# Rescheduling the first pass of the two-level adjacency product: earlier multiply units, corner and mirror order, and a second PSUM bank for step 1's column transposes

A Trainium2 kernel in raw Bass, reviewed for correctness before it was run.

## The reference

~~~python
import numpy as np
import jax
import jax.numpy as jnp
def _softmax(x, axis=-1):
    return jax.nn.softmax(x, axis=axis)
def _gelu(x):
    return jax.nn.gelu(x, approximate=True)
def _silu(x):
    return jax.nn.silu(x)
def _sigmoid(x):
    return jax.nn.sigmoid(x)
def _layernorm(x, axis=-1, eps=1e-05):
    m = jnp.mean(x, axis=axis, keepdims=True)
    v = jnp.var(x, axis=axis, keepdims=True)
    return (x - m) / jnp.sqrt(v + eps)
def _scatter_add(tgt, idx, src, axis=0):
    return tgt.at[idx].add(src)
def _segment_sum(src, seg, n):
    return jax.ops.segment_sum(src, seg, n)
kernel_name = 'mk_adj_resnorm_d1_adj_r2_fb550d'
def setup_inputs(seed: int=0):
    np.random.seed(seed)
    _w = jnp.asarray
    def _rec_inputs():
        import jax
        import jax.numpy as jnp
        _gk = jax.random.key(seed)
        x = 7.22e-05 + 1 * jax.random.normal(jax.random.fold_in(_gk, 1), (2048, 512), jnp.float32)
        _w = (1.0 + jnp.arange(2048, dtype=jnp.float32)) ** (-0.5)
        _w = _w / _w.mean()
        _pij = jnp.clip(0.000976562 * _w[:, None] * _w[None, :], 0.0, 1.0)
        _a = jax.random.uniform(jax.random.fold_in(_gk, 2), (2048, 2048)) < _pij
        _a = jnp.logical_or(_a, jnp.swapaxes(_a, -1, -2))
        _a = jnp.logical_or(_a, jnp.eye(2048, dtype=bool))
        _af = _a.astype(jnp.float32)
        _d = jnp.maximum(_af.sum(-1), 1.0) ** (-0.5)
        _af = _af * _d[..., :, None] * _d[..., None, :]
        adj = _af
        return (x, adj)
    x, adj = _rec_inputs()
    def _L0_gnn_setup():
        import jax, jax.numpy as jnp
        import numpy as np
        N = 4096
        D = 512
        def adjacent_mat(adj):
            adj = adj + jnp.eye(adj.shape[0], dtype=adj.dtype)
            deg = jnp.sum(adj, axis=1)
            dinv = jnp.where(deg > 0, deg ** (-0.5), 0.0).astype(adj.dtype)
            return dinv[:, None] * adj * dinv[None, :]
        key = jax.random.key(seed)
        k1, k2 = jax.random.split(key)
        x = jax.random.normal(k1, (N, D), dtype=jnp.float32)
        Coefficient2 = 1e-08 * jnp.ones((N, N), dtype=jnp.float32)
        A = jax.random.uniform(k2, (N, N), dtype=jnp.float32)
        return {'x': x, 'Coefficient2': Coefficient2, 'A': A}
    _L0_gnn_all = _L0_gnn_setup()
    _L0_gnn_in = {k: v for k, v in _L0_gnn_all.items() if k in ()}
    del _L0_gnn_all
    return {'x': x, 'adj': adj}
def reference(x, adj):
    import jax
    import jax.numpy as jnp
    def _L0_gnn_ref(x, Coefficient2, A):
        import jax, jax.numpy as jnp
        import numpy as np
        N = 4096
        D = 512
        def adjacent_mat(adj):
            adj = adj + jnp.eye(adj.shape[0], dtype=adj.dtype)
            deg = jnp.sum(adj, axis=1)
            dinv = jnp.where(deg > 0, deg ** (-0.5), 0.0).astype(adj.dtype)
            return dinv[:, None] * adj * dinv[None, :]
        A_c = jax.lax.stop_gradient(A)
        adj = adjacent_mat((A_c + A_c.T) * 0.5)
        y = Coefficient2 @ adj
        y = y @ x
        return y
    x = _layernorm(x + _L0_gnn_ref(x, adj, adj), axis=-1)
    return x
_drawn_inputs = setup_inputs
def setup_inputs(seed=0):
    import zlib
    import numpy as np
    out = dict(_drawn_inputs(seed))
    spreads = {}
    factors = {}
    for name, (base, spread) in spreads.items():
        noise = np.random.default_rng([zlib.crc32(name.encode()), seed]).standard_normal(out[name].shape)
        drawn = base * np.exp(spread * noise) if base else spread * noise
        out[name] = jnp.asarray(drawn.astype(out[name].dtype))
    for name, factor in factors.items():
        out[name] = (out[name] * factor).astype(out[name].dtype)
    return out
~~~

## The kernel before

This version passed the check below.

~~~python
def build(nc, x, adj, out):
    from contextlib import ExitStack
    import concourse.bass as bass
    from concourse import mybir
    F32, F32R = mybir.dt.float32, mybir.dt.float32r
    ALU = mybir.AluOpType
    ACT = mybir.ActivationFunctionType
    AXIS = mybir.AxisListType
    P = 128
    N, D = x.shape
    NB = N // P
    G = 4
    NR = NB - G
    CB = 4
    NC = NB // CB
    S = 32
    NS = P // S
    SLOTS = 6
    KEPT = 4
    F = 4
    PANEL = NB * P * F
    LOT = G * P * F
    EPS = 1e-5
    TINY = 1e-30
    REST = [3, 2, 1] + list(range(NR - 1, G - 1, -1))
    MADE = list(range(NR, NB)) + [0] + REST
    GROUPS = [3, 0, 2, 1]
    a_rows = adj.rearrange("(b p) (n c) -> b p n c", p=P, c=P)
    a_cols = adj.rearrange("(k p) (m c) -> m p k c", p=P, c=P)
    a_strips = adj.rearrange("(m q u) (g s c) -> m s q u g c", u=NS, q=S, s=NS, c=P)
    x_rows = x.rearrange("(b p) d -> b p d", p=P)
    out_rows = out.rearrange("(b p) d -> b p d", p=P)
    ctx = ExitStack()
    with ctx:
        place = [1152]
        def at(name, shape, dt, offset):
            return nc.alloc_sbuf_tensor_at(name, shape, dt, offset=offset)
        def room(size):
            offset = place[0]
            place[0] += -(-size // 32) * 32
            return offset
        def sb(name, shape, dt):
            size = F
            for n in shape[1:]:
                size *= n
            return at(name, shape, dt, room(size))
        def sem(name):
            return ctx.enter_context(nc.semaphore(name))
        u_hi = sb("u_hi", [P, NB, D], F32R)
        u_lo_at = room(NB * D * F)
        u_lo = at("u_lo", [P, NB, D], F32R, u_lo_at)
        u_x = at("u_x", [P, NB, D], F32, u_lo_at)
        store_at = room((NR - 1) * PANEL)
        store = at("store", [P, NR - 1, NB, P], F32, store_at)
        store_lo = at("store_lo", [P, NR - 1, NB, P], F32R, store_at)
        w_hi_at = room(2 * PANEL)
        w_hi = at("w_hi", [P, 2, NB, P], F32R, w_hi_at)
        early_at = place[0]
        col_slots = [sb(f"col_slot{j}", [P, NB - 2 - j, P], F32) for j in range(3)]
        c0_at = room(PANEL)
        c0 = at("c0", [P, NB, P], F32, c0_at)
        c0_lo = at("c0_lo", [P, NB, P], F32R, c0_at)
        col_acc = sb("col_acc", [P, NB - 1, P], F32)
        lots_at = room(KEPT * 2 * LOT)
        lots_s, lots_r = [[at(f"lots_{name}{j}", [P, n, 2, G, P], dt, where) for j, (n, where) in
                           enumerate(((KEPT, lots_at), (SLOTS - KEPT, w_hi_at + PANEL)))]
                          for name, dt in (("s", F32), ("r", F32R))]
        w_next = at("w_next", [P, NB, P], F32R, early_at)
        x_res = at("x_res", [P, 2, D], F32, early_at)
        y_out = at("y_out", [P, 2, D], F32, early_at + 2 * D * F)
        z3_at = early_at + PANEL
        z0_at = z3_at + 2 * CB * D * F
        z_raw_at = z0_at + 2 * CB * D * F
        z_raw = at("z_raw", [P, 2, 2, D], F32R, z_raw_at)
        assert z_raw_at + 2 * 2 * D * F <= place[0]
        def panel_at(p):
            return store_at + (p - 1) * PANEL
        z = {g: at(f"z{g}", [P, 2, CB, D], F32R, where) for g, where in
             ((3, z3_at), (0, z0_at), (2, panel_at(2)), (1, panel_at(10)))}
        strips = [at(f"strips{j}", [P, NS, NC, P], F32, panel_at(p)) for j, p in enumerate((1, 9))]
        turned = [at(f"turned{j}", [P, NB, P], F32, panel_at(p)) for j, p in enumerate((8, 7))]
        w2_lo = [at(f"w2_lo{j}", [P, NB, P], F32R, panel_at(p)) for j, p in enumerate((6, 5))]
        ident = sb("ident", [P, P], F32)
        ident2 = sb("ident2", [P, P], F32)
        ones = sb("ones", [P, 1], F32)
        mhalf = sb("mhalf", [P, 1], F32)
        part_sum = sb("part_sum", [P, NB, 5], F32)
        row_sum = sb("row_sum", [P, NB], F32)
        deg = sb("deg", [P, NB], F32)
        deg_pos = sb("deg_pos", [P, NB], F32)
        deg_safe = sb("deg_safe", [P, NB], F32)
        deg_pow = sb("deg_pow", [P, NB], F32)
        dinv = sb("dinv", [P, NB], F32)
        dinv_half = sb("dinv_half", [P, NB], F32)
        stats = sb("stats", [P, 2, 6], F32)
        mean_var = sb("mean_var", [P, 2, 2], F32)
        var_eps = sb("var_eps", [P, 2], F32)
        rstd = sb("rstd", [P, 2], F32)
        ps = ctx.enter_context(nc.psum_tensor("ps", [P, 8, CB * P], F32))
        acc_last = [ps[:, m] for m in range(G)]
        acc_first = ps[:, G]
        csum = ps[:, G + 1]
        tp = [ps[:, n].rearrange("p (b c) -> p b c", c=P) for n in (G + 2, G + 3)]
        parked = [ps[:, m].rearrange("p (b c) -> p b c", c=P) for m in range(G)]
        acc_rest = [ps[:, G + 3], csum, ps[:, G + 2], ps[:, 0]]
        acc2 = [ps[:, 1], ps[:, 2]]
        s_const = sem("constants_made")
        s_ident = sem("ident_made")
        s_in = [sem(f"step_loaded{k}") for k in range(NB)]
        s_in0 = [sem(f"step0_half_loaded{h}") for h in range(2)]
        s_x = [sem(f"x_loaded{k}") for k in range(NB)]
        s_tc = sem("cols_transposed")
        s_add = sem("row_chunk_added")
        s_c0 = sem("col0_chunk_added")
        s_d0 = sem("col0_diag_added")
        s_diag = sem("store_diag_added")
        s_diagl = sem("lot_diag_added")
        s_tm = sem("row_mirrored_in_psum")
        s_mir = sem("mirror_stored")
        s_mhi = sem("corner_hi_ready")
        s_mlo = sem("corner_lo_ready")
        s_near = sem("next_col_acc_made")
        s_ca = sem("last_col_acc_made")
        s_cb = sem("col_acc_made")
        s_ones = sem("col_sum_in_psum")
        s_rsum = sem("row_summed")
        s_deg = sem("deg_made")
        s_safe = sem("deg_safe_made")
        s_pos = sem("deg_pos_made")
        s_pow = sem("deg_pow_made")
        s_dinv = sem("dinv_made")
        s_dhalf = sem("dinv_half_made")
        s_uh = sem("u_hi_ready")
        s_ul = sem("u_lo_ready")
        s_whi = sem("lot_hi_ready")
        s_wlo = sem("lot_lo_ready")
        s_p0hi = sem("panel0_hi_ready")
        s_p0lo = sem("panel0_lo_ready")
        s_prod = sem("step_multiplied")
        s_hi = sem("rest_hi_ready")
        s_lo = sem("rest_lo_ready")
        s_mm = sem("rest_panel_done")
        s_zh = sem("z_hi_ready")
        s_zl = sem("z_lo_ready")
        s_zstrip = [sem(f"z_in_strips{j}") for j in range(2)]
        s_row2 = [sem(f"strips_loaded{j}") for j in range(2)]
        s_at = sem("strips_turned")
        s_hi2 = sem("hi2_ready")
        s_lo2 = sem("lo2_ready")
        s_mm2 = sem("panel2_done")
        s_xres = [sem(f"xres_loaded{j}") for j in range(2)]
        s_res = sem("residual_added")
        s_stat = sem("stats_made")
        s_var = sem("var_made")
        s_veps = sem("var_eps_made")
        s_rstd = sem("rstd_made")
        s_y = sem("y_normalised")
        s_out = [sem(f"out_stored{j}") for j in range(2)]
        block = ctx.enter_context(nc.Block())
        def slot_of(k):
            return KEPT + k if k < SLOTS - KEPT else k % KEPT
        def lot(k, lots, part):
            j = slot_of(k)
            return lots[0][:, j, part] if j < KEPT else lots[1][:, j - KEPT, part]
        def lot_sum(k):
            return lot(k, lots_s, 0)
        def lot_lo(k):
            return lot(k, lots_r, 0)
        def lot_hi(k):
            return lot(k, lots_r, 1)
        def row(k, b0, b1):
            if b1 == 1:
                return c0[:, 0:1]
            if b0 >= NR:
                return lot_sum(k)[:, b0 - NR:b1 - NR]
            return store[:, b0 - 1:b1 - 1, k]
        def col(k, b0, b1):
            return c0[:, b0:b1] if k == 0 else col_slots[(k - 1) % 3][:, b0 - k - 1:b1 - k - 1]
        def chunks_of(k):
            if k == 0:
                return [(0, 1), (1, 5), (5, 9), (9, NR), (NR, NB)]
            return [(b, min(b + CB, NR)) for b in range(k, NR, CB)] + [(max(k, NR), NB)]
        def chunk_at(k):
            return sum(len(chunks_of(j)) for j in range(k))
        def mirrors_of(k):
            return [(i, max(b0, k + 1), b1) for i, (b0, b1) in enumerate(chunks_of(k)) if b1 > k + 1]
        def mirror_at(k):
            return sum(len(mirrors_of(j)) for j in range(1, min(k, NR)))
        MIRRORS = mirror_at(NR)
        FIRST = chunks_of(0)[1:]
        FIRST = [(0, FIRST[0][1])] + FIRST[1:]
        def first_group(k):
            return next(n for n, (b0, b1) in enumerate(FIRST) if b0 <= k < b1)
        def near_chunk(k):
            return chunk_at(k) + next(i for i, (b0, b1) in enumerate(chunks_of(k)) if b0 <= k + 1 < b1) + 1
        def last_part(k):
            return (max(k + 2, NR), NB) if k + 2 < NB else None
        def main_part(k):
            return (k + 2, NR) if k + 2 < NR else None
        def last_parts(k):
            return sum(last_part(j) is not None for j in range(k))
        def main_parts(k):
            return sum(main_part(j) is not None for j in range(k))
        def hi_of(n):
            return w_next if n == 1 else w_hi[:, (n + 1) % 2 if n == 0 else n % 2]
        def w_hi2(j):
            return w_hi[:, 1 - j]
        def place_of(m):
            return S * (m % CB), m // CB
        def z_before(n):
            return 64 * (n // 2)
        @block.sync
        def _(sp):
            def load_first():
                h = 9
                sp.dma_start(c0[:, 1:h], a_cols[0, :, 1:h]).then_inc(s_in0[0], 16)
                sp.dma_start(c0[:, 0:1], a_rows[0, :, 0:1]).then_inc(s_in0[0], 16)
                sp.dma_start(store[:, 0:h - 1, 0], a_rows[0, :, 1:h]).then_inc(s_in0[0], 16)
                sp.dma_start(c0[:, h:NB], a_cols[0, :, h:NB]).then_inc(s_in0[1], 16)
                sp.dma_start(store[:, h - 1:NR - 1, 0], a_rows[0, :, h:NR]).then_inc(s_in0[1], 16)
                sp.dma_start(lot_sum(0), a_rows[0, :, NR:NB]).then_inc(s_in0[1], 16)
                sp.dma_start(u_x[:, 0], x_rows[0]).then_inc(s_x[0], 16)
            def load_step(k):
                if k < NR:
                    sp.dma_start(store[:, k - 1:NR - 1, k], a_rows[k, :, k:NR]).then_inc(s_in[k], 16)
                if k < NB - 1:
                    if k > 3:
                        sp.wait_ge(s_tc, chunk_at(k - 2))
                    sp.dma_start(col(k, k + 1, NB), a_cols[k, :, k + 1:NB]).then_inc(s_in[k], 16)
                if k >= SLOTS:
                    sp.wait_ge(s_prod, k - KEPT + 1)
                b = max(k, NR)
                sp.dma_start(lot_sum(k)[:, b - NR:G], a_rows[k, :, b:NB]).then_inc(s_in[k], 16)
                sp.dma_start(u_x[:, k], x_rows[k]).then_inc(s_x[k], 16)
            def z_to_strips(n):
                part, g = place_of(MADE[n])
                sp.wait_ge(s_zl, n + 1)
                for t in (0, 2, 1, 3):
                    sp.dma_start(z[g][part:part + S, :, t].bitcast(F32),
                                 z_raw[S * t:S * t + S, n % 2].bitcast(F32)).then_inc(s_zstrip[n % 2], 16)
            def load_strips(q, j):
                for s in (0, 2, 1, 3):
                    sp.dma_start(strips[j][S * s:S * s + S], a_strips[q, s]).then_inc(s_row2[j], 16)
            load_first()
            for k in range(1, NB):
                load_step(k)
            for n in range(NB):
                z_to_strips(n)
                if n == 7:
                    sp.wait_ge(s_mm, 3)
                    load_strips(0, 0)
                if n == 10:
                    sp.wait_ge(s_mm, 6)
                    load_strips(1, 1)
                if n == 12:
                    for j in range(2):
                        sp.dma_start(x_res[:, j], x_rows[j]).then_inc(s_xres[j], 16)
            def next_panel(q, j):
                sp.wait_ge(s_at, NC * (q + 1))
                load_strips(q + 2, j)
                sp.wait_ge(s_res, q + 1)
                sp.dma_start(x_res[:, j], x_rows[q + 2]).then_inc(s_xres[j], 16)
                store_out(q, j)
            def store_out(q, j):
                sp.wait_ge(s_y, q + 1)
                sp.dma_start(out_rows[q], y_out[:, j]).then_inc(s_out[j], 16)
            with sp.Fori(0, NB // 2 - 1) as i:
                for j in range(2):
                    next_panel(2 * i + j, j)
            for j in range(2):
                store_out(NB - 2 + j, j)
            for j in range(2):
                sp.wait_ge(s_out[j], 16 * (NB // 2))
        @block.gpsimd
        def _(pool):
            nc.gpsimd.memset(ones[:], 1.0).then_inc(s_const, 1)
            nc.gpsimd.memset(ident[:], 0.0).then_inc(s_const, 1)
            nc.gpsimd.memset(ident2[:], 0.0).then_inc(s_const, 1)
            nc.gpsimd.memset(mhalf[:], -0.5).then_inc(s_const, 1)
            nc.gpsimd.memset(col_acc[:], 0.0).then_inc(s_const, 1)
            pool.wait_ge(s_const, 5)
            for t, v in ((ident, 1.0), (ident2, 2.0)):
                nc.gpsimd.affine_select(out=t[:], in_=t[:], compare_op=ALU.not_equal, fill=v, base=0,
                                        pattern=[[-1, P]], channel_multiplier=1).then_inc(s_ident, 1)
            pool.wait_ge(s_ident, 2)
            def accumulate(k, b0, b1, signal):
                nc.gpsimd.tensor_tensor(col_acc[:, b0 - 1:b1 - 1], col_acc[:, b0 - 1:b1 - 1], row(k, b0, b1),
                                        ALU.add).then_inc(signal, 1)
            def invert_root(k):
                pool.wait_ge(s_safe, k + 1)
                nc.gpsimd.tensor_tensor(deg_pow[:, k:k + 1], deg_safe[:, k:k + 1], mhalf[:],
                                        ALU.pow).then_inc(s_pow, 1)
                pool.wait_ge(s_pow, k + 1)
                pool.wait_ge(s_pos, k + 1)
                nc.gpsimd.tensor_tensor(dinv[:, k:k + 1], deg_pow[:, k:k + 1], deg_pos[:, k:k + 1],
                                        ALU.mult).then_inc(s_dinv, 1)
            for k in range(NB):
                if k < NB - 1:
                    if k >= 1:
                        pool.wait_ge(s_ca, last_parts(k))
                        pool.wait_ge(s_cb, main_parts(k))
                    pool.wait_ge(s_add, near_chunk(k))
                    accumulate(k, k + 1, k + 2, s_near)
                if last_part(k):
                    pool.wait_ge(s_add, chunk_at(k + 1))
                    accumulate(k, *last_part(k), s_ca)
                invert_root(k)
                if main_part(k):
                    accumulate(k, *main_part(k), s_cb)
                if 1 <= k < NR:
                    diag = store[:, k - 1, k]
                    nc.gpsimd.tensor_tensor(diag, diag, ident2[:], ALU.add).then_inc(s_diag, 1)
            def rstd_of(q, j):
                pool.wait_ge(s_veps, q + 1)
                nc.gpsimd.tensor_tensor(rstd[:, j:j + 1], var_eps[:, j:j + 1], mhalf[:], ALU.pow).then_inc(s_rstd, 1)
            with pool.Fori(0, NB // 2) as i:
                for j in range(2):
                    rstd_of(2 * i + j, j)
        @block.tensor
        def _(pe):
            def passes(out_, hi, lo, mov_hi, mov_lo, first, last):
                nc.tensor.matmul(out_, hi, mov_hi, start=first, stop=False)
                nc.tensor.matmul(out_, hi, mov_lo, start=False, stop=False)
                return nc.tensor.matmul(out_, lo, mov_hi, start=False, stop=last)
            def first_step():
                for i, (b0, b1) in enumerate(chunks_of(0)):
                    if i in (0, 3):
                        pe.wait_ge(s_in0[i // 3], 48)
                    if i >= 2:
                        pe.wait_ge(s_add, i - 1)
                    for b in range(b0, b1):
                        if i:
                            nc.tensor.transpose(parked[i - 1][:, b - b0], row(0, b, b + 1)[:, 0], ident[:])
                    for b in range(b0, b1):
                        last = nc.tensor.transpose(tp[i % 2][:, b - b0], c0[:, b], ident[:])
                    last.then_inc(s_tc, 1)
            def transpose_cols(k, i, b0, b1):
                pe.wait_ge(s_add, chunk_at(k) + i)
                if k > NR + 1:
                    pe.wait_ge(s_mlo, k - 1 - NR)
                for b in range(b0, b1):
                    src = row(k, b, b + 1) if b == k else col(k, b, b + 1)
                    last = nc.tensor.transpose(tp[0][:, b - b0], src[:, 0], ident[:])
                last.then_inc(s_tc, 1)
            def mirror(k, n, i, b0, b1):
                pe.wait_ge(s_add, chunk_at(k) + i + 1)
                if n:
                    pe.wait_ge(s_mir, n)
                for b in range(b0, b1):
                    last = nc.tensor.transpose(tp[1][:, b - b0], row(k, b, b + 1)[:, 0], ident[:])
                last.then_inc(s_tm, 1)
            def mirror_corner(k):
                pe.wait_ge(s_diagl, k - NR + 1)
                pe.wait_ge(s_add, chunk_at(k + 2))
                for b in range(k + 1, NB):
                    last = nc.tensor.transpose(tp[0][:, b - k - 1], row(k, b, b + 1)[:, 0], ident[:])
                last.then_inc(s_tm, 1)
            def col_sums(k):
                pe.wait_ge(s_near, k)
                pe.wait_ge(s_deg, k)
                nc.tensor.matmul(csum[:, k:k + 1], col_acc[:, k - 1], ones[:], start=True, stop=True).then_inc(s_ones, 1)
            def multiply_unit(k, m):
                if m == 0:
                    pe.wait_ge(s_ul, k + 1)
                    pe.wait_ge(s_wlo, k + 1)
                    if k == 0:
                        pe.wait_ge(s_c0, len(FIRST))
                    if k > NR:
                        pe.wait_ge(s_mlo, k - NR)
                if m < G:
                    last = passes(acc_last[m], lot_hi(k)[:, m], lot_lo(k)[:, m], u_hi[:, k], u_lo[:, k],
                                  k == 0, k == NB - 1)
                else:
                    pe.wait_ge(s_p0lo, first_group(k) + 1)
                    last = passes(acc_first, w_hi[:, 0, k], c0_lo[:, k], u_hi[:, k], u_lo[:, k],
                                  k == 0, k == NB - 1)
                    last.then_inc(s_prod, 1)
            def multiply_rest(n, tiles):
                p = REST[n]
                for t in tiles:
                    if n == 0 and t == 0:
                        pe.wait_ge(s_mir, MIRRORS)
                    if t % CB == 0:
                        pe.wait_ge(s_lo, NC * n + t // CB + 1)
                    last = passes(acc_rest[n % 4], hi_of(n)[:, t], store_lo[:, p - 1, t], u_hi[:, t], u_lo[:, t],
                                  t == 0, t == NB - 1)
                if t == NB - 1:
                    last.then_inc(s_mm, 1)
            pe.wait_ge(s_ident, 2)
            first_step()
            for k in range(1, NB):
                cols_left = list(enumerate(chunks_of(k)))
                mirrors_left = [(mirror_at(k - 1) + n, m) for n, m in enumerate(mirrors_of(k - 1))] if 2 <= k <= NR else []
                units_left = list(range(G + 1)) if k >= 2 else []
                pe.wait_ge(s_in[k], 16 * ((k < NR) + (k < NB - 1) + 1))
                summed = False
                while cols_left or mirrors_left or units_left:
                    if cols_left:
                        i, (b0, b1) = cols_left.pop(0)
                        transpose_cols(k, i, b0, b1)
                    if mirrors_left:
                        n, (i, b0, b1) = mirrors_left.pop(0)
                        mirror(k - 1, n, i, b0, b1)
                    if units_left:
                        multiply_unit(k - 2, units_left.pop(0))
                    if not summed:
                        col_sums(k)
                        summed = True
                if k > NR:
                    multiply_rest(0, range(CB * (k - NR - 1), CB * (k - NR)))
                    mirror_corner(k - 1)
            for m in range(G + 1):
                multiply_unit(NB - 2, m)
            multiply_rest(0, range(CB * (NB - NR - 1), NB - 2))
            for m in range(G + 1):
                multiply_unit(NB - 1, m)
            multiply_rest(0, range(NB - 2, NB))
            for n in range(1, len(REST)):
                if n == 2:
                    pe.wait_ge(s_mlo, G - 1)
                elif n > 2:
                    pe.wait_ge(s_zl, n + 2 if n > 3 else 1)
                multiply_rest(n, range(NB))
            def multiply2(q, j, ready=lambda i: None):
                for i, g in enumerate(GROUPS):
                    ready(i)
                    pe.wait_ge(s_lo2, NC * q + i + 1)
                    for t in range(CB):
                        last = passes(acc2[j], w_hi2(j)[:, CB * g + t], w2_lo[j][:, CB * g + t],
                                      z[g][:, 0, t], z[g][:, 1, t],
                                      i == 0 and t == 0, i == NC - 1 and t == CB - 1)
                last.then_inc(s_mm2, 1)
            def z_ready(i):
                for j in range(2):
                    pe.wait_ge(s_zstrip[j], 128 * (i + 1))
            multiply2(0, 0, z_ready)
            multiply2(1, 1)
            with pe.Fori(1, NB // 2) as i:
                for j in range(2):
                    q = 2 * i + j
                    pe.wait_ge(s_res, q - 1)
                    multiply2(q, j)
        @block.scalar
        def _(act):
            def lot_high(k):
                if k < NR:
                    act.wait_ge(s_add, chunk_at(k + 1))
                else:
                    act.wait_ge(s_diagl, k - NR + 1)
                b = max(k, NR) - NR
                nc.scalar.activation(lot_hi(k)[:, b:G], lot_sum(k)[:, b:G], ACT.Copy).then_inc(s_whi, 1)
            def store_mirrors(k):
                for n, (i, b0, b1) in enumerate(mirrors_of(k)):
                    act.wait_ge(s_tm, mirror_at(k) + n + 1)
                    nc.scalar.activation(store[:, k - 1, b0:b1], tp[1][:, 0:b1 - b0], ACT.Copy).then_inc(s_mir, 1)
            def corner_high(k):
                act.wait_ge(s_tm, MIRRORS + k - NR + 1)
                act.wait_ge(s_prod, NB - KEPT)
                j = slot_of(k + 1)
                nc.scalar.activation(lots_r[0][:, j:j + NB - 1 - k, 1, k - NR], tp[0][:, 0:NB - 1 - k],
                                     ACT.Copy).then_inc(s_mhi, 1)
            def first_high(n):
                act.wait_ge(s_c0, n + 1)
                if n == 0:
                    act.wait_ge(s_d0, 1)
                b0, b1 = FIRST[n]
                nc.scalar.activation(w_hi[:, 0, b0:b1], c0[:, b0:b1], ACT.Copy).then_inc(s_p0hi, 1)
            def u_high(k):
                act.wait_ge(s_x[k], 16)
                act.wait_ge(s_dinv, k + 1)
                nc.scalar.activation(u_hi[:, k], u_x[:, k], ACT.Copy, scale=dinv[:, k:k + 1]).then_inc(s_uh, 1)
            def rest_high(n, cs=range(NC)):
                if n == 0:
                    act.wait_ge(s_prod, SLOTS - KEPT)
                elif n == 1:
                    act.wait_ge(s_tc, chunk_at(NB))
                elif n == 2:
                    act.wait_ge(s_prod, NB)
                else:
                    act.wait_ge(s_mm, n - 1 if n > 3 else 1)
                act.wait_ge(s_mir, mirror_at(REST[0] + 1) if n == 0 else MIRRORS)
                act.wait_ge(s_diag, REST[0] if n == 0 else NR - 1)
                for c in cs:
                    nc.scalar.activation(hi_of(n)[:, CB * c:CB * c + CB], store[:, REST[n] - 1, CB * c:CB * c + CB],
                                         ACT.Copy).then_inc(s_hi, 1)
            def z_high(n, src):
                m = MADE[n]
                if n >= 2:
                    act.wait_ge(s_zstrip[n % 2], z_before(n))
                nc.scalar.activation(z_raw[:, n % 2, 0], src, ACT.Copy, scale=dinv_half[:, m:m + 1]).then_inc(s_zh, 1)
            def z_rest(n):
                act.wait_ge(s_mm, n + 1)
                z_high(G + 1 + n, acc_rest[n % 4])
            for k in range(NB):
                if 1 <= k - 1 < NR:
                    store_mirrors(k - 1)
                if k >= 1:
                    u_high(k - 1)
                if k > NR:
                    corner_high(k - 1)
                lot_high(k)
                if k < len(FIRST):
                    first_high(k)
                if NR - NC <= k < NR:
                    rest_high(0, range(k - NR + NC, k - NR + NC + 1))
            u_high(NB - 1)
            rest_high(1)
            act.wait_ge(s_prod, NB)
            act.wait_ge(s_dhalf, 1)
            z_high(0, acc_last[0])
            z_high(1, acc_last[1])
            rest_high(2)
            z_high(2, acc_last[2])
            z_high(3, acc_last[3])
            z_high(4, acc_first)
            z_rest(0)
            rest_high(3)
            z_rest(1)
            for n in range(2, len(REST) - 2):
                z_rest(n)
                rest_high(n + 2)
            def high2(q, j):
                act.wait_ge(s_mm2, q - 1)
                high2_chunks(q, j)
            def high2_chunks(q, j):
                for i, g in enumerate(GROUPS):
                    act.wait_ge(s_at, NC * q + i + 1)
                    nc.scalar.activation(w_hi2(j)[:, CB * g:CB * g + CB], turned[j][:, CB * g:CB * g + CB],
                                         ACT.Copy).then_inc(s_hi2, 1)
            z_rest(len(REST) - 2)
            high2_chunks(0, 0)
            z_rest(len(REST) - 1)
            high2_chunks(1, 1)
            with act.Fori(1, NB // 2) as i:
                for j in range(2):
                    high2(2 * i + j, j)
        @block.vector
        def _(dve):
            def add_chunk(k, i, b0, b1):
                dve.wait_ge(s_tc, chunk_at(k) + i + 1)
                w = row(k, b0, b1)
                bank = tp[i % 2 if k == 0 else 0]
                nc.vector.scalar_tensor_tensor(w, bank[:, 0:b1 - b0], 1.0, w, ALU.mult, ALU.add,
                                               accum_out=part_sum[:, k, i:i + 1]).then_inc(s_add, 1)
            def degrees(k):
                n = len(chunks_of(k))
                dve.wait_ge(s_add, chunk_at(k + 1))
                if n > 1:
                    nc.vector.tensor_reduce(row_sum[:, k:k + 1], part_sum[:, k, 0:n], AXIS.X, ALU.add).then_inc(s_rsum, 1)
                else:
                    nc.vector.tensor_scalar(row_sum[:, k:k + 1], part_sum[:, k, 0:1], 1.0, None, ALU.mult).then_inc(s_rsum, 1)
                dve.wait_ge(s_rsum, k + 1)
                if k == 0:
                    nc.vector.tensor_scalar(deg[:, 0:1], row_sum[:, 0:1], 0.5, None, ALU.mult).then_inc(s_deg, 1)
                else:
                    dve.wait_ge(s_ones, k)
                    nc.vector.tensor_scalar(deg[:, k:k + 1], csum[:, k:k + 1], row_sum[:, k:k + 1], 0.5, ALU.add,
                                            ALU.mult).then_inc(s_deg, 1)
                dve.wait_ge(s_deg, k + 1)
                nc.vector.tensor_scalar(deg_safe[:, k:k + 1], deg[:, k:k + 1], 1.0, TINY, ALU.add,
                                        ALU.max).then_inc(s_safe, 1)
                nc.vector.tensor_scalar(deg_pos[:, k:k + 1], deg[:, k:k + 1], -1.0, None, ALU.is_gt).then_inc(s_pos, 1)
            def add_col0(n):
                b0, b1 = chunks_of(0)[n + 1]
                nc.vector.tensor_tensor(c0[:, b0:b1], parked[n][:, 0:b1 - b0], c0[:, b0:b1], ALU.add).then_inc(s_c0, 1)
            def first_low(n):
                dve.wait_ge(s_p0hi, n + 1)
                b0, b1 = FIRST[n]
                nc.vector.tensor_tensor(c0_lo[:, b0:b1], c0[:, b0:b1], w_hi[:, 0, b0:b1], ALU.subtract).then_inc(s_p0lo, 1)
            def lot_low(k):
                dve.wait_ge(s_whi, k + 1)
                dve.wait_ge(s_ca, last_parts(k + 1))
                dve.wait_ge(s_near, min(k + 1, NB - 1))
                if 1 <= k < NR:
                    dve.wait_ge(s_tm, mirror_at(k + 1))
                elif NR <= k < NB - 1:
                    dve.wait_ge(s_tm, MIRRORS + k - NR + 1)
                b = max(k, NR) - NR
                nc.vector.tensor_tensor(lot_lo(k)[:, b:G], lot_sum(k)[:, b:G], lot_hi(k)[:, b:G],
                                        ALU.subtract).then_inc(s_wlo, 1)
            def corner_low(k):
                dve.wait_ge(s_mhi, k - NR + 1)
                j = slot_of(k + 1)
                slots = slice(j, j + NB - 1 - k)
                nc.vector.tensor_tensor(lots_r[0][:, slots, 0, k - NR], tp[0][:, 0:NB - 1 - k],
                                        lots_r[0][:, slots, 1, k - NR], ALU.subtract).then_inc(s_mlo, 1)
            def u_low(k):
                dve.wait_ge(s_uh, k + 1)
                nc.vector.scalar_tensor_tensor(u_lo[:, k], u_x[:, k], dinv[:, k:k + 1], u_hi[:, k],
                                               ALU.mult, ALU.subtract).then_inc(s_ul, 1)
            def rest_low(n, cs=range(NC)):
                dve.wait_ge(s_cb, main_parts(REST[0] if n == 0 else NB))
                dve.wait_ge(s_near, REST[0] if n == 0 else NB - 1)
                for c in cs:
                    dve.wait_ge(s_hi, NC * n + c + 1)
                    tiles = slice(CB * c, CB * c + CB)
                    nc.vector.tensor_tensor(store_lo[:, REST[n] - 1, tiles], store[:, REST[n] - 1, tiles],
                                            hi_of(n)[:, tiles], ALU.subtract).then_inc(s_lo, 1)
            def z_low(n, src):
                m = MADE[n]
                dve.wait_ge(s_zh, n + 1)
                nc.vector.scalar_tensor_tensor(z_raw[:, n % 2, 1], src, dinv_half[:, m:m + 1], z_raw[:, n % 2, 0],
                                               ALU.mult, ALU.subtract).then_inc(s_zl, 1)
            dve.wait_ge(s_ident, 2)
            for k in range(NB):
                for i, (b0, b1) in enumerate(chunks_of(k)):
                    add_chunk(k, i, b0, b1)
                degrees(k)
                if k == 0:
                    nc.vector.tensor_tensor(c0[:, 0], c0[:, 0], ident2[:], ALU.add).then_inc(s_d0, 1)
                    for n in range(len(FIRST)):
                        add_col0(n)
                if k >= NR:
                    diag = lot_sum(k)[:, k - NR]
                    nc.vector.tensor_tensor(diag, diag, ident2[:], ALU.add).then_inc(s_diagl, 1)
                if k > NR:
                    corner_low(k - 1)
                if k >= 1:
                    lot_low(k - 1)
                    u_low(k - 1)
                    if k - 1 < len(FIRST):
                        first_low(k - 1)
                if NR - NC <= k < NR:
                    rest_low(0, range(k - NR + NC, k - NR + NC + 1))
            lot_low(NB - 1)
            u_low(NB - 1)
            nc.vector.tensor_scalar(dinv_half[:], dinv[:], 0.5, None, ALU.mult).then_inc(s_dhalf, 1)
            rest_low(1)
            z_low(0, acc_last[0])
            z_low(1, acc_last[1])
            rest_low(2)
            z_low(2, acc_last[2])
            z_low(3, acc_last[3])
            z_low(4, acc_first)
            def z_rest(n):
                z_low(G + 1 + n, acc_rest[n % 4])
            def turn(q, i, j):
                g = GROUPS[i]
                nc.vector.transpose(turned[j][:, CB * g:CB * g + CB].rearrange("p t (q u) -> p u t q", u=NS),
                                    strips[j][:, :, g].rearrange("p u (t b) -> p u t b", b=S)).then_inc(s_at, 1)
            def low2(q, i, j):
                dve.wait_ge(s_hi2, NC * q + i + 1)
                tiles = slice(CB * GROUPS[i], CB * GROUPS[i] + CB)
                nc.vector.tensor_tensor(w2_lo[j][:, tiles], turned[j][:, tiles], w_hi2(j)[:, tiles],
                                        ALU.subtract).then_inc(s_lo2, 1)
            z_rest(0)
            rest_low(3)
            z_rest(1)
            for n in range(2, len(REST) - 2):
                z_rest(n)
                rest_low(n + 2)
                if n >= len(REST) - 4:
                    q = n - (len(REST) - 4)
                    dve.wait_ge(s_row2[q], 64)
                    dve.wait_ge(s_mm, n + 1)
                    for i in range(NC):
                        turn(q, i, q)
            z_rest(len(REST) - 2)
            for i in range(NC):
                low2(0, i, 0)
            z_rest(len(REST) - 1)
            for i in range(NC):
                low2(1, i, 1)
            def panel2(q, i, j):
                dve.wait_ge(s_row2[j], 64 * i + 64)
                dve.wait_ge(s_lo2, NC * (q - 1))
                turn(q, 0, j)
                dve.wait_ge(s_mm2, q - 1)
                for c in range(1, NC):
                    turn(q, c, j)
                    low2(q, c - 1, j)
                low2(q, NC - 1, j)
            def finish(q, i, j, again):
                dve.wait_ge(s_xres[j], 16 * i + 16)
                if again:
                    dve.wait_ge(s_out[j], 16 * i)
                dve.wait_ge(s_mm2, q + 1)
                nc.vector.tensor_tensor(y_out[:, j], acc2[j], x_res[:, j], ALU.add).then_inc(s_res, 1)
                dve.wait_ge(s_res, q + 1)
                nc.vector.bn_stats(stats[:, j], y_out[:, j]).then_inc(s_stat, 1)
                dve.wait_ge(s_ident, 2)
                dve.wait_ge(s_stat, q + 1)
                nc.vector.bn_aggr(mean_var[:, j], stats[:, j]).then_inc(s_var, 1)
                dve.wait_ge(s_var, q + 1)
                nc.vector.tensor_scalar(var_eps[:, j:j + 1], mean_var[:, j, 1:2], EPS, None,
                                        ALU.add).then_inc(s_veps, 1)
                dve.wait_ge(s_rstd, q + 1)
                nc.vector.tensor_scalar(y_out[:, j], y_out[:, j], mean_var[:, j, 0:1], rstd[:, j:j + 1],
                                        ALU.subtract, ALU.mult).then_inc(s_y, 1)
            finish(0, 0, 0, False)
            panel2(2, 1, 0)
            finish(1, 0, 1, False)
            with dve.Fori(1, NB // 2 - 1) as i:
                for j in range(2):
                    q = 2 * i + j
                    panel2(q + 1, i + j, 1 - j)
                    finish(q, i, j, True)
            panel2(NB - 1, NB // 2 - 1, 1)
            finish(NB - 2, NB // 2 - 1, 0, True)
            finish(NB - 1, NB // 2 - 1, 1, True)
def kernel(x, adj):
    import numpy as np
    import concourse.bacc as bacc
    from concourse import mybir
    from concourse.bass_utils import run_bass_kernel_spmd
    nc = bacc.Bacc("TRN2", target_bir_lowering=False, num_devices=1, dynamic_dma_scratch_size=1024)
    arrays = {"x": np.ascontiguousarray(x), "adj": np.ascontiguousarray(adj)}
    aps = [nc.dram_tensor(n, a.shape, mybir.dt.float32, kind="ExternalInput").ap() for n, a in arrays.items()]
    out = nc.dram_tensor("out", arrays["x"].shape, mybir.dt.float32, kind="ExternalOutput").ap()
    build(nc, *aps, out)
    return run_bass_kernel_spmd(nc, [arrays], core_ids=[0]).results[0]["out"]
~~~

## The change

The change tightens the software pipeline of the first pass. Multiply units of step k-1 now begin in step k, as `done_by` lays out. The last mirror of each row goes first, so that its lot can be split sooner. `lot_low` and `u_low` move in between the chunk adds, and `invert_root` moves ahead of the bulk accumulation. In step 1, where no mirror uses the second transpose bank, the column transposes alternate over both banks so that TensorE can run one chunk ahead of VectorE.

~~~diff
--- before.py
+++ after.py
@@ -182,9 +182,10 @@
             return [(b, min(b + CB, NR)) for b in range(k, NR, CB)] + [(max(k, NR), NB)]
         def chunk_at(k):
             return sum(len(chunks_of(j)) for j in range(k))
         def mirrors_of(k):
-            return [(i, max(b0, k + 1), b1) for i, (b0, b1) in enumerate(chunks_of(k)) if b1 > k + 1]
+            parts = [(i, max(b0, k + 1), b1) for i, (b0, b1) in enumerate(chunks_of(k)) if b1 > k + 1]
+            return parts[-1:] + parts[:-1]
         def mirror_at(k):
             return sum(len(mirrors_of(j)) for j in range(1, min(k, NR)))
         MIRRORS = mirror_at(NR)
         FIRST = chunks_of(0)[1:]
@@ -200,8 +201,14 @@
         def last_parts(k):
             return sum(last_part(j) is not None for j in range(k))
         def main_parts(k):
             return sum(main_part(j) is not None for j in range(k))
+        def done_by(k):
+            if k < 2 or k >= NR:
+                return (G + 1) * max(k, 0)
+            return (G + 1) * k - 3
+        def bank_of(k, i):
+            return i % 2 if k < 2 else 0
         def hi_of(n):
             return w_next if n == 1 else w_hi[:, (n + 1) % 2 if n == 0 else n % 2]
         def w_hi2(j):
             return w_hi[:, 1 - j]
@@ -300,12 +307,11 @@
                         pool.wait_ge(s_ca, last_parts(k))
                         pool.wait_ge(s_cb, main_parts(k))
                     pool.wait_ge(s_add, near_chunk(k))
                     accumulate(k, k + 1, k + 2, s_near)
+                invert_root(k)
                 if last_part(k):
-                    pool.wait_ge(s_add, chunk_at(k + 1))
                     accumulate(k, *last_part(k), s_ca)
-                invert_root(k)
                 if main_part(k):
                     accumulate(k, *main_part(k), s_cb)
                 if 1 <= k < NR:
                     diag = store[:, k - 1, k]
@@ -334,14 +340,14 @@
                     for b in range(b0, b1):
                         last = nc.tensor.transpose(tp[i % 2][:, b - b0], c0[:, b], ident[:])
                     last.then_inc(s_tc, 1)
             def transpose_cols(k, i, b0, b1):
-                pe.wait_ge(s_add, chunk_at(k) + i)
+                pe.wait_ge(s_add, chunk_at(k) + i - (k == 1 and i > 0))
                 if k > NR + 1:
                     pe.wait_ge(s_mlo, k - 1 - NR)
                 for b in range(b0, b1):
                     src = row(k, b, b + 1) if b == k else col(k, b, b + 1)
-                    last = nc.tensor.transpose(tp[0][:, b - b0], src[:, 0], ident[:])
+                    last = nc.tensor.transpose(tp[bank_of(k, i)][:, b - b0], src[:, 0], ident[:])
                 last.then_inc(s_tc, 1)
             def mirror(k, n, i, b0, b1):
                 pe.wait_ge(s_add, chunk_at(k) + i + 1)
                 if n:
@@ -387,35 +393,35 @@
                 if t == NB - 1:
                     last.then_inc(s_mm, 1)
             pe.wait_ge(s_ident, 2)
             first_step()
+            units = [(j, m) for j in range(NB) for m in range(G + 1)]
             for k in range(1, NB):
                 cols_left = list(enumerate(chunks_of(k)))
                 mirrors_left = [(mirror_at(k - 1) + n, m) for n, m in enumerate(mirrors_of(k - 1))] if 2 <= k <= NR else []
-                units_left = list(range(G + 1)) if k >= 2 else []
+                units_left = units[done_by(k - 1):done_by(k)]
                 pe.wait_ge(s_in[k], 16 * ((k < NR) + (k < NB - 1) + 1))
-                summed = False
+                first = True
                 while cols_left or mirrors_left or units_left:
                     if cols_left:
                         i, (b0, b1) = cols_left.pop(0)
                         transpose_cols(k, i, b0, b1)
                     if mirrors_left:
                         n, (i, b0, b1) = mirrors_left.pop(0)
                         mirror(k - 1, n, i, b0, b1)
-                    if units_left:
-                        multiply_unit(k - 2, units_left.pop(0))
-                    if not summed:
+                    if units_left and (units_left[0][0] < k - 1 or k > NR or not cols_left and not mirrors_left):
+                        multiply_unit(*units_left.pop(0))
+                    if first:
                         col_sums(k)
-                        summed = True
+                        if k > NR:
+                            mirror_corner(k - 1)
+                        first = False
                 if k > NR:
                     multiply_rest(0, range(CB * (k - NR - 1), CB * (k - NR)))
-                    mirror_corner(k - 1)
-            for m in range(G + 1):
-                multiply_unit(NB - 2, m)
-            multiply_rest(0, range(CB * (NB - NR - 1), NB - 2))
-            for m in range(G + 1):
-                multiply_unit(NB - 1, m)
-            multiply_rest(0, range(NB - 2, NB))
+            multiply_rest(0, range(CB * (NB - NR - 1), NB - 1))
+            for unit in units[done_by(NB - 1):]:
+                multiply_unit(*unit)
+            multiply_rest(0, range(NB - 1, NB))
             for n in range(1, len(REST)):
                 if n == 2:
                     pe.wait_ge(s_mlo, G - 1)
                 elif n > 2:
@@ -448,10 +454,10 @@
                 else:
                     act.wait_ge(s_diagl, k - NR + 1)
                 b = max(k, NR) - NR
                 nc.scalar.activation(lot_hi(k)[:, b:G], lot_sum(k)[:, b:G], ACT.Copy).then_inc(s_whi, 1)
-            def store_mirrors(k):
-                for n, (i, b0, b1) in enumerate(mirrors_of(k)):
+            def store_mirrors(k, n0, n1):
+                for n, (i, b0, b1) in list(enumerate(mirrors_of(k)))[n0:n1]:
                     act.wait_ge(s_tm, mirror_at(k) + n + 1)
                     nc.scalar.activation(store[:, k - 1, b0:b1], tp[1][:, 0:b1 - b0], ACT.Copy).then_inc(s_mir, 1)
             def corner_high(k):
                 act.wait_ge(s_tm, MIRRORS + k - NR + 1)
@@ -492,19 +498,22 @@
                 act.wait_ge(s_mm, n + 1)
                 z_high(G + 1 + n, acc_rest[n % 4])
             for k in range(NB):
                 if 1 <= k - 1 < NR:
-                    store_mirrors(k - 1)
-                if k >= 1:
+                    store_mirrors(k - 1, 0, 1)
+                if 1 <= k <= NR:
                     u_high(k - 1)
+                if 1 <= k - 1 < NR:
+                    store_mirrors(k - 1, 1, NC)
                 if k > NR:
                     corner_high(k - 1)
                 lot_high(k)
+                if k >= NR:
+                    u_high(k)
                 if k < len(FIRST):
                     first_high(k)
                 if NR - NC <= k < NR:
                     rest_high(0, range(k - NR + NC, k - NR + NC + 1))
-            u_high(NB - 1)
             rest_high(1)
             act.wait_ge(s_prod, NB)
             act.wait_ge(s_dhalf, 1)
             z_high(0, acc_last[0])
@@ -602,10 +611,15 @@
                 nc.vector.scalar_tensor_tensor(z_raw[:, n % 2, 1], src, dinv_half[:, m:m + 1], z_raw[:, n % 2, 0],
                                                ALU.mult, ALU.subtract).then_inc(s_zl, 1)
             dve.wait_ge(s_ident, 2)
             for k in range(NB):
+                n = len(chunks_of(k))
                 for i, (b0, b1) in enumerate(chunks_of(k)):
                     add_chunk(k, i, b0, b1)
+                    if 1 <= k < NR and i == min(1, n - 2):
+                        lot_low(k - 1)
+                    if 1 <= k < NR and i == min(2, n - 2):
+                        u_low(k - 1)
                 degrees(k)
                 if k == 0:
                     nc.vector.tensor_tensor(c0[:, 0], c0[:, 0], ident2[:], ALU.add).then_inc(s_d0, 1)
                     for n in range(len(FIRST)):
@@ -614,17 +628,19 @@
                     diag = lot_sum(k)[:, k - NR]
                     nc.vector.tensor_tensor(diag, diag, ident2[:], ALU.add).then_inc(s_diagl, 1)
                 if k > NR:
                     corner_low(k - 1)
-                if k >= 1:
+                if k >= NR:
                     lot_low(k - 1)
+                if k == NR:
                     u_low(k - 1)
-                    if k - 1 < len(FIRST):
-                        first_low(k - 1)
+                if k >= NR:
+                    u_low(k)
+                if 1 <= k <= len(FIRST):
+                    first_low(k - 1)
                 if NR - NC <= k < NR:
                     rest_low(0, range(k - NR + NC, k - NR + NC + 1))
             lot_low(NB - 1)
-            u_low(NB - 1)
             nc.vector.tensor_scalar(dinv_half[:], dinv[:], 0.5, None, ALU.mult).then_inc(s_dhalf, 1)
             rest_low(1)
             z_low(0, acc_last[0])
             z_low(1, acc_last[1])
~~~

## The check

The check is the build for the chip, then a run in the instruction-level simulator with its race detector on. The run must end, and the outputs must be finite and agree with the reference within bounds. The ways it can end:

A. it passes
B. a data race: two accesses to the same memory (SBUF, PSUM or DRAM) that nothing orders, a PSUM bank conflict among them
C. a semaphore race: a wait that different increments can meet, or an increment or clear that is not ordered with a wait and can change what the wait sees
D. deadlock or hang: instructions wait on each other for ever, whether the build finds the cycle, the simulator stops, or the run times out
E. NaN or inf turns up in an output or on the way
F. wrong values: finite, but they differ from the reference by more than the check allows
G. a read of memory that was never written or still holds another tile's data, or an access out of bounds
H. the build refuses the kernel: no space, an operand or instruction that the hardware rules do not allow, or a check of the builder such as low-precision accumulation
I. the chip stops the program with an error

## The review, before the run

**Counts.** NB=16 and NR=12. `chunk_at` gives 0, 5, 9, 13, 17 for k=0..4. `mirrors_of(1)` has four entries, so `mirror_at(2)` is 4.

**Transpose banks in step 1 (least trusted).** TensorE now writes `tp[bank_of(k, i)]`, and `bank_of(1, i)` is `i % 2`. Chunks 0 to 3 of step 1 therefore land in `tp[0]`, `tp[1]`, `tp[0]`, `tp[1]`. The reader is `add_chunk`, which the diff does not touch: `bank = tp[i % 2 if k == 0 else 0]`. For k=1 it always reads `tp[0]`.

The guard was loosened at the same time to `pe.wait_ge(s_add, chunk_at(k) + i - (k == 1 and i > 0))`:
- Chunk 1 waits for `s_add` >= 5 and writes `tp[1]`.
- Chunk 2 waits for `s_add` >= 6 and writes `tp[0]`.
- `s_add` = 6 means only that `add_chunk(1, 0)` has finished.
- `add_chunk(1, 1)` waits for `s_tc` >= 7, which is chunk 1's transposes, and then reads four tiles of `tp[0]`.

Nothing orders that read with TensorE's write of chunk 2 into the same bank. The end of `add_chunk(1, 0)` releases chunk 2, and `s_tc` >= 7 releases the read, so they can also overlap in time. This is a VectorE read against a TensorE write on one PSUM bank and the same partitions, the collision the Trainium skill's PSUM page describes.

Without the race, the values would still be wrong. Chunk 1 would add chunk 0's transposes, and chunk 3 would add chunk 2's plus a stale tile.

**Mirror wait in `lot_low`.** A second fault lies one step later. VectorE now calls `lot_low(1)` after chunk 1 of step 2. That function still has `dve.wait_ge(s_tm, mirror_at(k + 1))`, so it needs `s_tm` >= 4, meaning all four mirrors of row 1. TensorE issues one column chunk and then one mirror per trip. The fourth mirror follows `transpose_cols(2, 3)`, which waits for `s_add` >= 12. VectorE has reached 11 and adds chunk 2 only after `lot_low(1)`. TensorE holds at `s_add` 12 and VectorE at `s_tm` 4, so neither moves. Putting the lot mirror first would allow a wait of `mirror_at(k) + 1`, but the wait was not changed. The run reaches this only after step 1's race.

**Checked and found safe**
- Pool drops `s_add >= chunk_at(k + 1)` before `last_part`. `invert_root(k)` now runs first and waits for `s_safe`, which VectorE raises in `degrees(k)` after that same `s_add` count.
- Step 1's multiply units (0,0) to (0,4) run after all its column chunks. `s_wlo` and `s_ul` come from `lot_low(0)` and `u_low(0)`, which need no mirror. `s_c0` >= 4 protects the parked banks 0 to 3.
- Unit (0,4) needs `s_p0lo` >= 1, raised by `first_low(0)` after `degrees(1)`. `degrees(1)` needs `col_sums(1)`, which is issued before the units.
- `done_by` gives 0, 5, 7, 12, …, 52, 60, 65, 70, 75, and the tail takes 75 to 80. Every unit is issued once and in order.
- ScalarE's split `store_mirrors(k - 1, 0, 1)` and `(1, NC)` covers every mirror once, in the same reordered list TensorE uses.
- Step 2's mirrors into `tp[1]` follow step 1's writes on the same engine, and no reader of that bank is pending.
- Shapes, dtypes and allocation are unchanged, so the build has nothing new to refuse.

**What shows first.** The unordered bank access in step 1 comes before the step 2 stall, so a detector that works as instructions run stops there. If races were reported only after a completed run, the stall would be seen instead.

A 2%, B 66%, C 2%, D 26%, E 0.5%, F 2%, G 1%, H 0.3%, I 0.2%

Forecast: B

## The result

The version failed with a data race.

~~~text
PsumBankConflict: PSUM bank conflict (core 0): DVE READ(ps) and the earlier PE WRITE(ps) both use PSUM bank 6, partitions 0-31, and nothing orders them: the earlier instruction is PE instruction #43 and engine DVE is only synchronized with PE instructions through #40. Two engines may not access one 2048-byte PSUM bank within the same 32-partition quadrant at the same time, reads included and whether or not their bytes overlap (here partitions 0-127 on PE and 0-127 on DVE): the bank is one single-ported RAM per partition and the hardware does not arbitrate. On trn2 the NEFF runs to completion and NRT reports TRAINIUM_NC_ERROR_TYPE_PSUM_COLLISION (NRT_EXEC_COMPLETED_WITH_ERR, code 1004), a colliding read can return corrupted data and a colliding Activation or DVE write is mostly dropped; measured for every pairing of a PE write, an Activation read or write and a DVE read or write in one block, clean across quadrants and across banks. Order the two with a semaphore wait, or put them on different banks. (neuron-cc's scheduler fences such pairs, in a pass concourse does not run; Tile serializes the accesses to each PSUM bank.)
Prior Instruction I-625 :  PE Matmult out=[dt.float32@ps_set+3328:[[4096, 128], [1, 128]]] in=[dt.float32@ident_79_set:[[128, 128], [1, 128]], dt.float32@col_slot0_55_set+1152:[[1792, 128], [1, 128]]] start_tensor_calc=True stop_tensor_calc=True is_transpose=True tile_size=(128, 128) tile_position=(0, 0)  update:S[cols_transposed]++1
Current Instruction I-2509 : DVE TensorScalarPtr wait:S[cols_transposed]>=7 out=[dt.float32@store_52_set+8320:[[22528, 128], [2048, 4], [1, 128]], dt.float32@part_sum_83_set+6:[[80, 128], [1, 1]]] in=[dt.float32@ps_set+3072:[[4096, 128], [1, 512]], 1, dt.float32@store_52_set+8320:[[22528, 128], [2048, 4], [1, 128]]] op0=AluOpType.mult reverse0=False op1=AluOpType.add reverse1=False apply_transpose=False is_tensor_scalar_addr=False is_scalar_tensor_tensor=True is_tensor_tensor_scan=False negate_second_output=False  update:S[row_chunk_added]++1
~~~

## The repair

A later version passed the same check. Against the failing version:

~~~diff
--- before.py
+++ after.py
@@ -400,7 +400,15 @@
                 mirrors_left = [(mirror_at(k - 1) + n, m) for n, m in enumerate(mirrors_of(k - 1))] if 2 <= k <= NR else []
                 units_left = units[done_by(k - 1):done_by(k)]
                 pe.wait_ge(s_in[k], 16 * ((k < NR) + (k < NB - 1) + 1))
-                first = True
+                if k > NR:
+                    t = CB * (k - NR - 1)
+                    cols_left = []
+                    transpose_cols(k, 0, *chunks_of(k)[0])
+                    col_sums(k)
+                    multiply_rest(0, [t])
+                    mirror_corner(k - 1)
+                    multiply_rest(0, range(t + 1, t + CB))
+                first = k <= NR
                 while cols_left or mirrors_left or units_left:
                     if cols_left:
                         i, (b0, b1) = cols_left.pop(0)
@@ -408,15 +416,11 @@
                     if mirrors_left:
                         n, (i, b0, b1) = mirrors_left.pop(0)
                         mirror(k - 1, n, i, b0, b1)
-                    if units_left and (units_left[0][0] < k - 1 or k > NR or not cols_left and not mirrors_left):
+                    if units_left and (units_left[0][0] < k - 1 or not cols_left and not mirrors_left):
                         multiply_unit(*units_left.pop(0))
                     if first:
                         col_sums(k)
-                        if k > NR:
-                            mirror_corner(k - 1)
                         first = False
-                if k > NR:
-                    multiply_rest(0, range(CB * (k - NR - 1), CB * (k - NR)))
             multiply_rest(0, range(CB * (NB - NR - 1), NB - 1))
             for unit in units[done_by(NB - 1):]:
                 multiply_unit(*unit)
@@ -548,7 +552,7 @@
             def add_chunk(k, i, b0, b1):
                 dve.wait_ge(s_tc, chunk_at(k) + i + 1)
                 w = row(k, b0, b1)
-                bank = tp[i % 2 if k == 0 else 0]
+                bank = tp[bank_of(k, i)]
                 nc.vector.scalar_tensor_tensor(w, bank[:, 0:b1 - b0], 1.0, w, ALU.mult, ALU.add,
                                                accum_out=part_sum[:, k, i:i + 1]).then_inc(s_add, 1)
             def degrees(k):
@@ -581,7 +585,7 @@
                 dve.wait_ge(s_ca, last_parts(k + 1))
                 dve.wait_ge(s_near, min(k + 1, NB - 1))
                 if 1 <= k < NR:
-                    dve.wait_ge(s_tm, mirror_at(k + 1))
+                    dve.wait_ge(s_tm, mirror_at(k) + 1)
                 elif NR <= k < NB - 1:
                     dve.wait_ge(s_tm, MIRRORS + k - NR + 1)
                 b = max(k, NR) - NR
~~~

## Which parts matter

Each of these was run through the same check:

- the repair without its part at lines 411 to 411 (from `if units_left and (units_left[0][0] < k - 1 or k > NR or not cols_left`) of the failing version: passed the check
- only the part of the repair at lines 551 to 551 (from `bank = tp[i % 2 if k == 0 else 0]`) of the failing version: deadlocked ("DeadlockException: Deadlock detected! / simulate(): machine quiescent with 23 timeline(s) still parked — deadlock: /   core 0 I-124: parked on SemWait { wait: SyncWait { sync_type: semaphore, id: 136, ant_name: Some("cols_transposed"), wait_mode: sem_ge_imm, wait_value: Some(13), wait_reg: None }, receive_overhead_ns: 0 }")
- the repair without its part at lines 403 to 403 (from `first = True`) of the failing version: deadlocked ("DeadlockException: Deadlock detected! / simulate(): machine quiescent with 17 timeline(s) still parked — deadlock: /   core 0 I-1187: parked on DeviceAcquire { device: Engine { engine: PE, component: WAIT_STAGE }, role: OTHER, parts: DeviceParts { mask: 65535, mode: 0 } }")
- the repair without its part at lines 584 to 584 (from `dve.wait_ge(s_tm, mirror_at(k + 1))`) of the failing version: deadlocked ("DeadlockException: Deadlock detected! / simulate(): machine quiescent with 23 timeline(s) still parked — deadlock: /   core 0 I-124: parked on SemWait { wait: SyncWait { sync_type: semaphore, id: 136, ant_name: Some("cols_transposed"), wait_mode: sem_ge_imm, wait_value: Some(13), wait_reg: None }, receive_overhead_ns: 0 }")
- only the part of the repair at lines 403 to 403 (from `first = True`) of the failing version: failed with a data race, as before
- only the part of the repair at lines 411 to 411 (from `if units_left and (units_left[0][0] < k - 1 or k > NR or not cols_left`) of the failing version: failed with a data race, as before

## Why

**The race.** The change lets TensorE write step 1's column chunks into alternating banks: `transpose_cols` uses `tp[bank_of(k, i)]`, and `bank_of` gives `i % 2` for k < 2. The guard is loosened with it, to `chunk_at(k) + i - (k == 1 and i > 0)`. The reader keeps `bank = tp[i % 2 if k == 0 else 0]`, so for k = 1 it always reads `tp[0]`, which is PSUM bank 6.

The message counts out to these two accesses:
- VectorE waits for `cols_transposed` >= 7 = `chunk_at(1)` + 1 + 1, and its accumulator is `part_sum` element 6 = 5·1 + 1. That is `add_chunk(1, 1)`. It reads 512 columns from 3072 = 6·512, so bank 6.
- TensorE wrote column 3328, tile 2 of bank 6, from `col_slot0` offset 1152 = 9·128. That is b = 11, the last tile of step 1's chunk 2, (9, 12).
- `first_step` issues 31 transposes. Chunk 0 brings the count to 35, `col_sums(1)` is #36, chunk 1 ends at #40 and chunk 2 at #43. VectorE's wait covers chunk 1 only, hence "only synchronized with PE instructions through #40".

Chunk 2 needs only `s_add` >= 6, the end of `add_chunk(1, 0)`. Nothing holds it back until `add_chunk(1, 1)` has read bank 6.

**The cure for the race** is `bank = tp[bank_of(k, i)]`. Chunk 1 is now read from bank 7, where it was written. Chunk 2 waits for bank 6's last reader (`s_add` 6), and chunk 3 for bank 7's (7). This also corrects the data, since chunk 1 would otherwise add whatever bank 6 holds, chunk 0's or chunk 2's transposes. With only this part the run got past the race and deadlocked. With only 403 or only 411 the race stayed.

**First hidden deadlock.** VectorE's code order in step 2 is adds 0 and 1 (`s_add` = 11), `lot_low(1)`, then add 2. TensorE's order is columns 2, its third mirror (`s_tm` = 3), columns 3, then its fourth mirror. `lot_low(1)` waits for `s_tm` >= `mirror_at(2)` = 4, behind columns 3, which wait for `s_add` >= 12, behind `lot_low(1)`. Waiting for `mirror_at(k) + 1` is sound because the only mirror that reads the lot is now first. The repair without this line deadlocked with the same printed wait as the run of 551 alone. That wait, `cols_transposed` >= 13, fits the sync queue's `chunk_at(k - 2)` at k = 5, a bystander.

**Second hidden deadlock.** At k = 13 the failing TensorE order is `transpose_cols(13, 0)`, `multiply_unit(12, 0)`, `col_sums(13)`, `mirror_corner(12)`. VectorE's is `add_chunk(13, 0)`, `degrees(13)`, `corner_low(12)`, `lot_low(12)`. The unit waits for `s_wlo` >= 13 from `lot_low(12)`. Ahead of that, `degrees(13)` waits for `s_ones` >= 13 from `col_sums(13)`, which stands behind the unit. The block at 403 puts `col_sums` and `mirror_corner` before the units. The repair without it deadlocked.

**No effect:** the edit at 411. In the repair, `cols_left` and `mirrors_left` are empty for k > NR, so the dropped `k > NR` term is redundant. The repair without it passed.

**Not settled.** The 403 deadlock message names only TensorE's wait stage, so the cycle at k = 13 comes from the code. The listing does not say whether the removed `if k > NR` blocks stayed removed in that run. By the code the unit precedes `col_sums(13)` either way. Parts 551 and 584 together without the rest were not run, nor was 584 alone.

## On a chip

Yes: the Trainium skill's PSUM page says that a TensorE write and a VectorE read on one bank and quadrant at once raise `PSUM_COLLISION` and mostly corrupt the read, and by the code chunk 1 would add the wrong transposes, chunk 0's or chunk 2's, even without a collision. The semaphore cycle in step 2 would then stall the kernel; this rests on the code and on the simulator's deadlock runs.

## The review in hindsight

The forecast was right, and the deciding step was comparing `tp[bank_of(k, i)]` in the writer with the untouched `tp[i % 2 if k == 0 else 0]` in the reader, then counting what `s_add` = 6 proves. The message shows the very pair it named: `add_chunk(1, 1)` against chunk 2 in bank 6. It also found the step 2 stall in `lot_low`, which the deadlocks of the run of 551 alone and of the repair without 584 bear out, and the race was reported first, as it said.

There is one real gap. "Every unit is issued once and in order" checked the numbering from `done_by`, but not whether each unit's waits can be met where it now stands. For k > NR the unit of step k - 1 is issued before `col_sums(k)`. `lot_low(k - 1)`, on which the unit waits, comes after `degrees(k)`, which needs that column sum. The review made this check for step 1 ("which is issued before the units") and not for k = 13, so it missed a second deadlock that the repair also had to remove.

## What to carry to other kernels

When a change lets a producer rotate over more banks and loosens its wait, check that every reader picks its bank by the same rule; otherwise the loosened wait protects the wrong bank. When work is moved earlier in an in-order engine's stream, list for each moved instruction what its wait needs and what stands ahead of that on the other engine, for each distinct range of the loop index. One reported fault can hide others: here two deadlocks lay behind the race.
